# A change to a kernel

A Trainium2 kernel in raw Bass. Each change is traced through the code before it is run; then its result is given, and at the end why.

## The inputs

The reference program's inputs, by name, type and shape:

~~~text
x: float32 [1250, 768]
src: int32 [41250]
dst: int32 [41250]
L0_gnn_Wsrc: float32 [2, 768, 768]
L0_gnn_bsrc: float32 [2, 768]
L0_gnn_Wdst: float32 [2, 768, 768]
L0_gnn_bdst: float32 [2, 768]
L0_gnn_attn: float32 [2, 8, 96]
L0_gnn_ln_w: float32 [2, 768]
L0_gnn_ln_b: float32 [2, 768]
L0_gnn_on_w: float32 [768]
L0_gnn_on_b: float32 [768]
L0_mix_W_qkv: float32 [768, 2304]
L0_mix_b_qkv: float32 [2304]
L0_mix_W_out: float32 [768, 768]
L0_mix_b_out: float32 [768]
L0_ffn_in_weight: float32 [384, 768]
L0_ffn_in_bias: float32 [384]
L0_ffn_out_weight: float32 [384, 768]
~~~

## The kernel

This version passes the check below. Parts that the changes do not touch are left out, as marked.

~~~python
from contextlib import ExitStack, contextmanager
import concourse.bass as bass
from concourse import mybir
F32, BF16, I32 = mybir.dt.float32, mybir.dt.bfloat16, mybir.dt.int32
ALU, ACT, AX = mybir.AluOpType, mybir.ActivationFunctionType, mybir.AxisListType
P = 128
N, D, E = 1250, 768, 41250
LAYERS, H = 2, 8
HD = D // H
NT = -(-N // P)
FULL = N // P
LAST = N - FULL * P
KC = D // P
HALF = D // 2
DX = D + H
HALFX = DX // 2
HK = P // H
HW = HD + 1
HM = 4
HH = H // HM
G = 4
ME = G * P
TILE_BITS = 7
# ... lines 24 to 29 stand in the diff
NM = NG * UNROLL
NMX = NM + UNROLL
TG = UNROLL * G
T = NM * G
SPLIT = 3
SLOTS = NMX * G
COLS = SLOTS // P
SP_ROWS = SPLIT * S
BANK = 512
FAR = 1e30
TINY = 1e-30
# ... lines 41 to 47 left out
EP, ER = 125, E // 125
RAW = -(-E // ME) * ME
assert RAW <= E + ME and EP * ER == E and KC * HK == HD and TG * H == P and 2 * MIX_D == P and COLS * P == SLOTS and 1 << TILE_BITS == P and T >= TILES
class Link:
    def __init__(self, engine, sem, at=0):
        self.engine, self.sem, self.at = engine, sem, at
    def __call__(self, instruction):
        self.at = self.at + 1
        instruction.then_inc(self.sem, 1)
        self.engine.wait_ge(self.sem, self.at)
def allocator(nc, ctx):
    def sb(name, shape, dtype=F32):
        return ctx.enter_context(nc.sbuf_tensor(name, shape, dtype))
# ... lines 61 to 71 left out
def rows_of(ap, t):
    return ap[:, bass.ds(t, 1), :].rearrange("p o d -> p (o d)")
def over(ap, n):
    return ap.unsqueeze(1).broadcast_to([ap.shape[0], n, ap.shape[1]])
class Norm:
# ... lines 77 to 79 left out
        self.mean = sb(name + "_mean", [P, NT])
        self.dev = sb(name + "_dev", [P, NT, 4])
        self.var = sb(name + "_var", [P, NT])
        self.rstd = sb(name + "_rstd", [P, NT])
        self.work = sb(name + "_work", [P, NT])
        self.stats_done, self.var_ready, self.root_ready, self.order, self.applied = sems
# ... lines 86 to 91 left out
    def vector(self, dve, data, gain=None, offset=None):
# ... lines 93 to 98 left out
    def scales(self, dve):
        step = Link(dve, self.order)
        dve.wait_ge(self.stats_done, 2 * NT)
        groups = self.stats[:].rearrange("p (t h) (e k) -> p t (h e) k", h=2, k=3)
        means, spreads = groups[:, :, :, 1], groups[:, :, :, 2]
# ... lines 104 to 109 left out
        step(dve.tensor_scalar(self.var[:], self.var[:], 0.25, LN_EPS, ALU.mult, ALU.add))
        step(dve.scalar_tensor_tensor(self.var[:], self.work[:], 1.0 / D, self.var[:], ALU.mult, ALU.add))
        dve.sem_inc(self.var_ready, 1)
        dve.wait_ge(self.root_ready, 1)
        step(dve.reciprocal(self.rstd[:], self.rstd[:]))
        step(dve.tensor_tensor(self.work[:], self.rstd[:], self.rstd[:], ALU.mult))
        step(dve.tensor_tensor(self.work[:], self.work[:], self.var[:], ALU.mult))
# ... lines 117 to 131 stand in the diff
            nc, ["x_loaded", "pad_zero", "const_made", *Norm.names("norm0")]))
        norm = Norm(allocator(nc, ctx), "norm0", norm_sems)
        with nc.Block() as block:
            @block.sync
            def _(sp):
                sp.dma_start(nodes[:, 0:FULL, :], x[0:FULL * P, :].rearrange("(t p) d -> p t d", p=P)).then_inc(x_loaded, 16)
                sp.wait_ge(pad_zero, 1)
                sp.dma_start(nodes[0:LAST, FULL, :], x[FULL * P:N, :]).then_inc(x_loaded, 16)
            @block.gpsimd
            def _(pool):
# ... lines 142 to 145 left out
                pool.affine_select(out=head_mask[:], in_=head_mask[:], compare_op=ALU.is_ge, fill=0.0, base=0,
                                   pattern=[[-HK, H]], channel_multiplier=1).then_inc(made, 1)
                pool.wait_ge(made, 4)
                pool.affine_select(out=head_mask[:], in_=head_mask[:], compare_op=ALU.is_ge, fill=0.0, base=HK - 1,
                                   pattern=[[HK, H]], channel_multiplier=-1).then_inc(made, 1)
                pool.affine_select(out=ident[:], in_=ident[:], compare_op=ALU.not_equal, fill=1.0, base=0,
                                   pattern=[[-1, P]], channel_multiplier=1).then_inc(made, 1)
                pool.affine_select(out=row_valid[:], in_=row_valid[:], compare_op=ALU.is_ge, fill=0.0, base=N - 1,
                                   pattern=[[-P, NT]], channel_multiplier=-1).then_inc(made, 1)
                pool.iota(iota_p[:], [[0, 1]], base=0, channel_multiplier=1,
                          allow_small_or_imprecise_dtypes=True).then_inc(made, 1)
                for q in range(QS):
                    pool.wait_ge(made, 8 + q)
# ... lines 159 to 165 stand in the diff
                norm.scalar(act)
            @block.vector
            def _(dve):
                dve.memset(nodes[:, FULL, :], 0.0).then_inc(pad_zero, 1)
                dve.wait_ge(x_loaded, 32)
                norm.vector(dve, nodes)
def pad_and_check(src, dst, nc, src_pad, dst_pad, unsorted, **_):
    with ExitStack() as ctx:
        sb = allocator(nc, ctx)
        zeros = sb("pc_zeros", [1, ME], I32)
        here_i, next_i = sb("pc_here_i", [EP, ER], I32), sb("pc_next_i", [EP, ER], I32)
        here, after, falls = sb("pc_here", [EP, ER]), sb("pc_after", [EP, ER]), sb("pc_falls", [EP, ER])
        count, ones = sb("pc_count", [EP, 1]), sb("pc_ones", [EP, P])
        ps = ctx.enter_context(nc.psum_tensor("pc_ps", [P, 1], F32))
        made, loaded, padded, order, counted, summed = ctx.enter_context(signals(
# ... lines 181 to 213 left out
def sort_edges(src, dst, nc, iota_p, src_pad, dst_pad, unsorted, src_raw, dst_raw, **_):
    C = RAW // ME
    with nc.If(nc.values_load(unsorted[0:1, 0:1], min_val=0, max_val=E) > 0):
        with ExitStack() as ctx:
# ... lines 218 to 221 left out
            row_i, row, junk = sb("so_row_i", [P, ME], I32), sb("so_row", [P, ME]), sb("so_junk", [P, ME])
            part, below = sb("so_part", [P, NT]), sb("so_below", [P, NT])
# ... lines 224 to 227 left out
            ps = ctx.enter_context(nc.psum_tensor("so_ps", [P, G], F32))
            made, raw_stored, row_loaded, row_free, order, ready, placed, place_ready, ends_loaded, place_seen = ctx.enter_context(signals(
# ... lines 230 to 232 left out
            COUNT_STEPS, PLACE_STEPS = NT + 2, 5 * NT + 1
            with nc.Block() as block:
# ... lines 235 to 275 left out
                def _(pe):
                    with pe.Fori(0, C) as c:
                        pe.wait_ge(ready, c + 1)
                        pe.wait_ge(place_ready, c + 1)
                        for j in range(G):
                            for t in range(NT):
                                last = pe.matmul(ps[:, j:j + 1], same[:, t, j * P:(j + 1) * P], ones[:], start=t == 0, stop=t == NT - 1)
                        last.then_inc(placed, 1)
                @block.vector
                def _(dve):
# ... lines 286 to 292 left out
                    at = step.at
# ... lines 294 to 301 left out
                    at = at + C * COUNT_STEPS
# ... lines 303 to 315 left out
def index_edges(dst, nc, ident, iota_p, iota_row, src_index, dst_local, block_of, new_run, end_run,
                tile_flags, src_pad, dst_pad, local_rows, global_rows, block_list, **_):
    with ExitStack() as ctx:
        sb = allocator(nc, ctx)
        before = sb("ix_before", [1, 1])
        dst_i, dst_f, junk = sb("ix_dst_i", [EP, ER], I32), sb("ix_dst_f", [EP, ER]), sb("ix_junk", [EP, ER])
        count, ones = sb("ix_count", [EP, NS]), sb("ix_ones", [EP, P])
        start = sb("ix_start", [P, NS + 1])
        first = sb("ix_first", [P, NS + 1])
# ... lines 325 to 330 stand in the diff
        rows = sb("ix_rows", [P, COLS, 2, P])
        mask, glob, local = sb("ix_mask", [P, COLS, P]), sb("ix_glob", [P, COLS, P]), sb("ix_local", [P, COLS, P])
        local_b = sb("ix_local_b", [P, COLS, P], BF16)
        around = sb("ix_around", [P, NG, P + 2])
        edge_of = sb("ix_edge_of", [H, 4, T])
        ps = ctx.enter_context(nc.psum_tensor("ix_ps", [P, 3, BANK], F32))
# ... lines 337 to 340 left out
        gathered = nc.alloc_semaphore("ix_gathered")
        with nc.Block() as block:
# ... lines 343 to 377 left out
            def _(dve):
# ... lines 379 to 393 left out
                step(dve.tensor_tensor(size[:], start[:, 1:], start[:, 0:NS], ALU.subtract))
                step(dve.tensor_scalar(size[:], size[:], float(P - 1), None, ALU.add))
                step(dve.tensor_copy(size_i[:], size[:]))
                step(dve.tensor_scalar(size_i[:], size_i[:], TILE_BITS, None, ALU.arith_shift_right))
                step(dve.tensor_copy(size[:], size_i[:]))
                step(dve.tensor_tensor_scan(first[:, 1:], none[:], size[:], 0.0, ALU.add, ALU.add))
# ... lines 400 to 405 stand in the diff
                step(dve.tensor_tensor(step_to[:], step_to[:], start[:, 1:NS], ALU.add))
                step(dve.tensor_tensor(step_to[:], step_to[:], start[:, 0:NS - 1], ALU.subtract))
                step(dve.tensor_tensor(part[:], passed[:], over(step_to[:], COLS), ALU.mult))
                step(dve.tensor_reduce(base[:], part[:], AX.X, ALU.add))
                step(dve.tensor_scalar(shift[:], tile_no[:], float(P), None, ALU.mult))
                step(dve.tensor_tensor(base[:], base[:], shift[:], ALU.add))
# ... lines 412 to 443 left out
                step(dve.tensor_scalar(tile_flags[:], tile_flags[:], -FAR, None, ALU.mult))
def persistent(nc, sb):
    def dram(name, shape, dtype=F32):
        return nc.dram_tensor(name, shape, dtype).ap()
    return dict(
        nc=nc,
# ... lines 450 to 456 stand in the diff
        src_index=sb("src_index", [P, NMX, G], I32),
        dst_local=sb("dst_local", [P, NMX, G]),
        block_of=sb("block_of", [1, SLOTS], I32),
        new_run=sb("new_run", [P, NG, P]),
# ... lines 461 to 478 left out
RELUS = 4
def project(layer, Wsrc, bsrc, Wdst, bdst, attn, dst_rows, sems, nc, ident, nodes, table, msg_table, **_):
    with ExitStack() as ctx:
        sb = allocator(nc, ctx)
# ... lines 483 to 492 left out
        turned = ctx.enter_context(nc.psum_tensor("pr_turned", [P, 2 * BANK], F32))
# ... lines 494 to 503 left out
        MOVES = SPLIT * QS * 16
        with nc.Block() as block:
            @block.sync
            def _(sp):
                sp.dma_start(prod[:], attn.rearrange("l h d -> l (h d)")[bass.ds(layer, 1), :].broadcast_to([P, D])).then_inc(attn_loaded, 16)
                for s, b in enumerate((bsrc, bdst)):
                    sp.dma_start(bias[s][:], b[bass.ds(layer, 1), :].broadcast_to([P, D])).then_inc(bias_loaded, 16)
                for s, (w, loaded) in enumerate(((Wsrc, src_w_loaded), (Wdst, dst_w_loaded))):
                    sp.dma_start(weights[s][:], w.rearrange("l k n -> (l k) n")[bass.ds(layer * D, D), :]
                                 .rearrange("(c p) n -> p c n", p=P)).then_inc(loaded, 16)
                with sp.Fori(0, NT // 2) as i:
                    for b in range(2):
                        t = i * 2 + b
                        sp.wait_ge(row_ready, t + 1)
                        sp.dma_start(table[bass.ds(t * P, P), :], src_row[b][:]).then_inc(row_stored, 16)
                        sp.wait_ge(msg_ready, t + 1)
                        sp.dma_start(msg_table[bass.ds(t * P, P), :], msg_row[:].rearrange("p h d -> p (h d)")).then_inc(row_stored, 16)
                        sp.wait_ge(row_stored, 32 * t + 32)
                        sp.sem_inc(row_free, 1)
# ... lines 523 to 529 stand in the diff
            @block.scalar
            def _(act):
                act.wait_ge(attn_loaded, 16)
                act.activation(attn_lin[:].rearrange("p (c h k) -> p c h k", c=KC, h=H),
                               prod[:].rearrange("p (h c k) -> p c h k", c=KC, h=H), ACT.Copy, scale=SLOPE).then_inc(attn_ready, 1)
                def copy_node(t, b):
                    act.activation(node[b][:], rows_of(nodes, t), ACT.Copy).then_inc(node_ready, 1)
                def copy_turned(t, b):
                    act.wait_ge(turned_done, t + 1)
# ... lines 539 to 565 left out
            def _(pe):
                def turn(t, b):
                    pe.wait_ge(node_ready, t + 1)
                    pe.wait_ge(node_t_ready, t + 1)
                    for c in range(KC):
                        last = pe.transpose(turned[:, c * P:(c + 1) * P], node[b][:, c * P:(c + 1) * P], ident[:])
                    last.then_inc(turned_done, 1)
                def product(t, b, w, loaded, ps, taken, done):
                    pe.wait_ge(loaded, 16)
                    pe.wait_ge(taken, t + 1)
                    for half in range(2):
                        for c in range(KC):
                            last = pe.matmul(ps[:, half, 0:HALF], node_t[b][:, c, :],
# ... lines 579 to 597 left out
            def _(dve):
# ... lines 599 to 605 left out
                with dve.Fori(0, NT // 2) as i:
                    for b in range(2):
# ... lines 608 to 610 left out
                        for row, ps, offset, taken, done in ((src_row[b], src_ps, bias[0], src_taken, src_done),
                                                             (dst_row, dst_ps, bias[1], dst_taken, dst_done)):
                            dve.wait_ge(done, t + 1)
                            for half in range(2):
                                heads = slice(half * H // 2, (half + 1) * H // 2)
# ... lines 616 to 620 left out
                            if row is dst_row:
                                dve.sem_inc(split_ready, 1)
                            else:
                                dve.sem_inc(row_ready, 1)
                        for s in range(SPLIT - 1):
                            dve.wait_ge(split_done, 3 * t + s + 1)
# ... lines 627 to 637 stand in the diff
        rows = [sb(f"lg_rows{b}", [P, G, DX]) for b in range(UNROLL)]
        index = [sb(f"lg_index{b}", [P, G], I32) for b in range(UNROLL)]
        local = [sb(f"lg_local{b}", [SP_ROWS, ME], BF16) for b in range(2)]
# ... lines 641 to 652 stand in the diff
        sems += [*names, *local_loaded]
        with nc.Block() as block:
            @block.sync
            def _(sp):
                for h in range(H):
                    sp.dma_start(attn_col[h * HK:(h + 1) * HK, :], attn.rearrange("l h d -> (l h d)")[bass.ds(layer * D + h * HD, HD)]
                                 .rearrange("(c k) -> k c", k=HK), allow_slow_non_contiguous=True).then_inc(attn_loaded, 16)
                def load_local(m, b):
                    sp.wait_ge(local_free, m + 1)
                    sp.dma_start(local[b % 2][:], local_rows[bass.ds(m * ME, ME)].rearrange("(o e) -> o e", o=1).broadcast_to([SP_ROWS, ME])).then_inc(local_loaded[b % 2], 16)
# ... lines 663 to 669 stand in the diff
            @block.gpsimd
            def _(pool):
                def gather(m, b):
                    pool.wait_ge(index_ready, m + 1)
                    pool.sem_inc(index_seen, 1)
                    for j in range(G):
# ... lines 676 to 679 left out
                with pool.Fori(0, NG) as i:
                    for b in range(UNROLL):
                        gather(i * UNROLL + b + AHEAD, (b + AHEAD) % UNROLL)
                for b in range(UNROLL):
                    pool.wait_ge(gathered[b], landed(layer, b, NG + (b < AHEAD)))
            @block.scalar
            def _(act):
# ... lines 687 to 695 stand in the diff
                for m in range(AHEAD):
                    copy_index(m, m)
                bend(0, 0)
# ... lines 699 to 706 stand in the diff
                    pe.wait_ge(gathered[b], landed(layer, b, round + 1))
                    pe.wait_ge(place_ready, m + 1)
                    for c in range(KC):
                        pe.wait_ge(turned_relu, m * KC + c + 1)
                        for j in range(G):
                            pe.matmul(turned[c][:, j * P:(j + 1) * P], dst_rows[:, bass.ds(at[j], 1), c * P:(c + 1) * P].rearrange("p o d -> p (o d)"),
                                      place[b][:, j * P:(j + 1) * P], start=True, stop=False)
                            last = pe.matmul(turned[c][:, j * P:(j + 1) * P], rows[b][:, j, c * P:(c + 1) * P], ident[:],
# ... lines 715 to 737 stand in the diff
                    dve.wait_ge(local_loaded[b % 2], 16 * (pair + 1))
                    dve.tensor_scalar(place[b][:], local[b % 2][:], node_of[0:SP_ROWS], None, ALU.is_equal).then_inc(place_ready, 1)
# ... lines 740 to 755 stand in the diff
                    dve.tensor_tensor(out, products[b % 2][:, :, 0:H], rows[b][:, :, D:DX], ALU.add).then_inc(products_taken, 1)
                    dve.wait_ge(products_taken, m + 3)
                    dve.sem_inc(rows_free, 1)
                step = Link(dve, order)
                dve.wait_ge(attn_loaded, 16 * H)
# ... lines 761 to 777 stand in the diff
        turned, left, right = sb("sm_turned", [P, NG, P]), sb("sm_left", [P, NG, P]), sb("sm_right", [P, NG, P])
        tail, kept = sb("sm_tail", [P, 2, NG]), sb("sm_kept", [P, 2, NG])
        tail_t, carry_t = sb("sm_tail_t", [2 * NG, P]), sb("sm_carry_t", [2 * NG, P])
# ... lines 781 to 784 left out
        ps = ctx.enter_context(nc.psum_tensor("sm_ps", [P, QUADS, BANK], F32))
        ps_tail = ctx.enter_context(nc.psum_tensor("sm_ps_tail", [P, BANK], F32))
        ps_carry = ctx.enter_context(nc.psum_tensor("sm_ps_carry", [P, BANK], F32))
        (filled, taken, tails_ready, tail_done, tail_ready, tails_moved, runs_ready, carry_ready, carry_stored, carries_moved,
         carry_done, shifted, exps, back, order, written) = names = [nc.alloc_semaphore("sm_" + s) for s in (
# ... lines 790 to 797 left out
        with nc.Block() as block:
            @block.tensor
            def _(pe):
                for g in range(NG):
                    last = pe.transpose(ps[:, g // 4, g % 4 * P:(g % 4 + 1) * P], logits[:, g].rearrange("p h t -> p (h t)"), ident[:])
# ... lines 803 to 808 left out
                for g in range(NG):
                    if g % 4 == 0:
                        pe.wait_ge(exps, g // 4 + 1)
                    last = pe.transpose(ps[:, g // 4, g % 4 * P:(g % 4 + 1) * P], turned[:, g, :], ident[:])
# ... lines 813 to 876 left out
def sum_messages(layer, weights, sums, msg_table, src_index, dst_local, block_of, iota_row, sems, nc, **_):
    with ExitStack() as ctx:
        sb = allocator(nc, ctx)
# ... lines 880 to 883 left out
        total = [ctx.enter_context(nc.psum_tensor(f"ms_total{b}", [P, 2, BANK], F32)) for b in range(2)]
        (index_ready, index_seen, rows_free, place_ready, spread_ready, totalled, cleared, added) = names = [nc.alloc_semaphore("ms_" + s) for s in (
            "index_ready", "index_seen", "rows_free", "place_ready", "spread_ready", "totalled", "cleared", "added")]
        gathered = [nc.alloc_semaphore(f"ms_gathered{b}") for b in range(UNROLL)]
        sems += names
        def part(b, j):
            return total[b % 2][:, j // 2, j % 2 * HH * HW:(j % 2 + 1) * HH * HW]
        with nc.Block() as block:
# ... lines 892 to 909 left out
            def _(act):
                def copy_index(m, b):
                    act.wait_ge(rows_free, m + 1)
                    act.activation(index[b][:], rows_of(src_index, m), ACT.Copy).then_inc(index_ready, 1)
# ... lines 914 to 919 left out
            def _(pe):
                pe.sem_inc(rows_free, UNROLL)
                with pe.Fori(0, NG) as i:
                    for b in range(UNROLL):
# ... lines 924 to 927 left out
                        for j in range(G):
                            for h in range(H):
                                at = h // HM * HW
                                last = pe.matmul(part(b, j)[h % HM * S:(h % HM + 1) * S, at:at + HW], spread[b % 2][:, j, h, :],
                                                 rows[b][:, j, h * HW:(h + 1) * HW], start=True, stop=True)
                        last.then_inc(totalled, 1)
# ... lines 934 to 936 left out
            def _(dve):
                def prepare(m, i, b):
                    dve.tensor_tensor(place[b % 2][:], over(iota_row[:, 0:S], G),
                                      rows_of(dst_local, m).unsqueeze(2).broadcast_to([P, G, S]), ALU.is_equal).then_inc(place_ready, 1)
# ... lines 941 to 948 stand in the diff
                        dve.wait_ge(added, G * m + (j + 2 * G))
                        dve.tensor_tensor(into, part(b, j), into, ALU.add).then_inc(added, 1)
                dve.memset(sums[:], 0.0).then_inc(cleared, 1)
                dve.wait_ge(cleared, 1)
# ... lines 953 to 962 stand in the diff
    with ExitStack() as ctx:
# ... lines 964 to 1032 stand in the diff
    with nc.Fori(0, LAYERS) as layer:
        with ExitStack() as ctx:
            with ExitStack() as inner:
                dst_rows = inner.enter_context(nc.sbuf_tensor("dst_rows", [SP_ROWS, NS, DX], BF16, side="right"))
                project(layer, Wsrc, bsrc, Wdst, bdst, attn, dst_rows, sems, **k)
                logits = allocator(nc, ctx)("logits", [P, NG + 1, H, TG])
                spare = nc.alloc_semaphore("spare_cleared")
# ... lines 1040 to 1047 left out
            sums = allocator(nc, ctx)("sums", [P, NS, HH * HW])
# ... lines 1049 to 1055 left out
def mix(x, W_qkv, b_qkv, W_out, b_out, nc, ident, nodes, row_valid, x_mix, **_):
    W_KV = 2 * D
    with ExitStack() as ctx:
        sb = allocator(nc, ctx)
# ... lines 1060 to 1062 left out
        with ExitStack() as inner:
# ... lines 1064 to 1069 left out
            turned = inner.enter_context(nc.psum_tensor("mx_turned", [P, 2 * BANK], F32))
            key_ps = inner.enter_context(nc.psum_tensor("mx_key_ps", [P, 2, BANK], F32))
            value_ps = inner.enter_context(nc.psum_tensor("mx_value_ps", [P, 2, BANK], F32))
            kv_ps = inner.enter_context(nc.psum_tensor("mx_kv_ps", [P, 2, BANK], F32))
# ... lines 1074 to 1078 left out
            with nc.Block() as block:
# ... lines 1080 to 1111 left out
                def _(pe):
                    def turn(t, b):
                        pe.wait_ge(node_ready, t + 1)
                        pe.wait_ge(turned_free, t + 1)
                        for c in range(KC):
                            last = pe.transpose(turned[:, c * P:(c + 1) * P], node[b][:, c * P:(c + 1) * P], ident[:])
                        last.then_inc(turned_done, 1)
                    def product(t, b, s, ps, taken, done):
                        pe.wait_ge(taken, t + 1)
                        for half in range(2):
                            at = s * D + half * HALF
                            for c in range(KC):
                                last = pe.matmul(ps[:, half, 0:HALF], node_t[b][:, c, :], w[:, c, at:at + HALF],
# ... lines 1125 to 1195 left out
        with ExitStack() as inner:
# ... lines 1197 to 1203 left out
            q_ps, num_ps, den_ps = ([inner.enter_context(nc.psum_tensor(f"mx_{s}_ps{b}", [P, BANK], F32)) for b in range(2)]
# ... lines 1205 to 1209 left out
            CUTS = [(at, min(BANK, NT * P - at)) for at in range(0, NT * P, BANK)]
# ... lines 1211 to 1310 left out
        total = nodes_t[:].rearrange("p c n -> p (c n)").rearrange("p (t d) -> p t d", t=NT)
        with ExitStack() as inner:
# ... lines 1313 to 1316 left out
            ps = [inner.enter_context(nc.psum_tensor(f"mx_out_ps{b}", [P, 2, BANK], F32)) for b in range(2)]
# ... lines 1318 to 1367 left out
        sb = allocator(nc, ctx)
        norm_h, norm_y = (Norm(sb, name, ctx.enter_context(signals(nc, Norm.names(name)))) for name in ("norm2", "norm3"))
        gain, offset = sb("fi_gain", [P, D]), sb("fi_offset", [P, D])
# ... lines 1371 to 1492 left out
~~~

## The check

Each version is built for the chip and then run in the instruction-level simulator with its race detector on. The run must end, and the outputs must be finite and agree with the reference within bounds. A version can fail by a data race, a semaphore race, a deadlock, NaN or inf, wrong values, a read of memory that it has not written, or a refusal by the build. The simulator fills memory that was never written with NaN and refuses most reads of bytes that still belong to an earlier tile.

## Change 1, to the kernel above

~~~diff
--- before.py
+++ after.py
@@ -24,6 +24,7 @@
 UNROLL = 4
 S = 32
 QS = P // S
+QS_BITS = 2
 NS = NT * QS
 TILES = (E + NS * (P - 1)) // P
 NG = -(-TILES // (G * UNROLL))
@@ -117,15 +118,20 @@
         step(dve.tensor_scalar(self.work[:], self.work[:], -0.5, 1.5, ALU.mult, ALU.add))
         step(dve.tensor_tensor(self.rstd[:], self.rstd[:], self.work[:], ALU.mult))
     def apply(self, dve, data, gain, offset):
-        with dve.Fori(0, NT) as t:
-            row, mean, rstd = rows_of(data, t), self.mean[:, bass.ds(t, 1)], self.rstd[:, bass.ds(t, 1)]
-            if gain is None:
-                dve.tensor_scalar(row, row, mean, rstd, ALU.subtract, ALU.mult).then_inc(self.applied, 1)
-            else:
-                dve.scalar_tensor_tensor(row, row, mean, gain[:], ALU.subtract, ALU.mult).then_inc(self.applied, 1)
-                dve.wait_ge(self.applied, t * 2 + 1)
-                dve.scalar_tensor_tensor(row, row, rstd, offset[:], ALU.mult, ALU.add).then_inc(self.applied, 1)
-        dve.wait_ge(self.applied, NT if gain is None else 2 * NT)
+        if gain is None:
+            with dve.Fori(0, NT) as t:
+                dve.tensor_scalar(rows_of(data, t), rows_of(data, t), self.mean[:, bass.ds(t, 1)], self.rstd[:, bass.ds(t, 1)],
+                                  ALU.subtract, ALU.mult).then_inc(self.applied, 1)
+            dve.wait_ge(self.applied, NT)
+        else:
+            with dve.Fori(0, NT) as t:
+                dve.scalar_tensor_tensor(rows_of(data, t), rows_of(data, t), self.mean[:, bass.ds(t, 1)], gain[:],
+                                         ALU.subtract, ALU.mult).then_inc(self.applied, 1)
+            with dve.Fori(0, NT) as t:
+                dve.wait_ge(self.applied, t + 1)
+                dve.scalar_tensor_tensor(rows_of(data, t), rows_of(data, t), self.rstd[:, bass.ds(t, 1)], offset[:],
+                                         ALU.mult, ALU.add).then_inc(self.applied, 1)
+            dve.wait_ge(self.applied, 2 * NT)
 def load_and_norm(x, nc, nodes, ident, iota_p, node_of, iota_row, row_valid, head_mask, **_):
     with ExitStack() as ctx:
         x_loaded, pad_zero, made, *norm_sems = ctx.enter_context(signals(
@@ -159,7 +165,7 @@
                     pool.iota(node_of[q * S:(q + 1) * S], [[0, 1]], base=0, channel_multiplier=1,
                               allow_small_or_imprecise_dtypes=True).then_inc(made, 1)
                 pool.wait_ge(made, 8 + QS)
-                pool.iota(iota_row[:], [[1, ME]], base=0, channel_multiplier=0,
+                pool.iota(iota_row[:], [[1, P]], base=0, channel_multiplier=0,
                           allow_small_or_imprecise_dtypes=True).then_inc(made, 1)
             @block.scalar
             def _(act):
@@ -325,6 +331,7 @@
         size, size_i, none = sb("ix_size", [P, NS]), sb("ix_size_i", [P, NS], I32), sb("ix_none", [P, NS])
         tile_no, step_to = sb("ix_tile_no", [P, COLS]), sb("ix_step", [P, NS - 1])
         passed, part = sb("ix_passed", [P, COLS, NS - 1]), sb("ix_part", [P, COLS, NS - 1])
+        quarter = sb("ix_quarter", [P, COLS], I32)
         blk, blk_i, shift = sb("ix_blk", [P, COLS]), sb("ix_blk_i", [P, COLS], I32), sb("ix_shift", [P, COLS])
         base, base_i, valid, end = sb("ix_base", [P, COLS]), sb("ix_base_i", [P, COLS], I32), sb("ix_valid", [P, COLS]), sb("ix_end", [P, COLS])
         rows_i = sb("ix_rows_i", [P, COLS, 2, P], I32)
@@ -400,6 +407,10 @@
                 step(dve.tensor_tensor(passed[:], over(first[:, 1:NS], COLS), tile_no[:].unsqueeze(2).broadcast_to([P, COLS, NS - 1]), ALU.is_le))
                 step(dve.tensor_reduce(blk[:], passed[:], AX.X, ALU.add))
                 step(dve.tensor_copy(blk_i[:], blk[:]))
+                step(dve.tensor_scalar(quarter[:], blk_i[:], QS - 1, None, ALU.bitwise_and))
+                step(dve.tensor_scalar(blk_i[:], blk_i[:], QS_BITS, None, ALU.arith_shift_right))
+                step(dve.tensor_scalar(quarter[:], quarter[:], NT, None, ALU.mult))
+                step(dve.tensor_tensor(blk_i[:], blk_i[:], quarter[:], ALU.add))
                 dve.sem_inc(lists_made, 1)
                 step(dve.tensor_tensor(step_to[:], first[:, 1:NS], first[:, 0:NS - 1], ALU.subtract))
                 step(dve.tensor_scalar(step_to[:], step_to[:], float(-P), None, ALU.mult))
@@ -450,7 +461,7 @@
         ident=sb("ident", [P, P]),
         iota_p=sb("iota_p", [P, 1]),
         node_of=sb("node_of", [P, 1]),
-        iota_row=sb("iota_row", [P, ME]),
+        iota_row=sb("iota_row", [P, P]),
         nodes=sb("nodes", [P, NT, D]),
         head_mask=sb("head_mask", [P, H]),
         row_valid=sb("row_valid", [P, NT]),
@@ -523,7 +534,7 @@
                         sp.wait_ge(split_done, SPLIT * t + SPLIT)
                         for s in range(SPLIT):
                             for q in range(QS):
-                                sp.dma_start(dst_rows[s * S:(s + 1) * S, bass.ds(t * QS + q, 1), :].rearrange("p o d -> p (o d)"),
+                                sp.dma_start(dst_rows[s * S:(s + 1) * S, bass.ds(t + q * NT, 1), :].rearrange("p o d -> p (o d)"),
                                              parts[b][q * S:(q + 1) * S, s, :]).then_inc(parts_moved, 16)
                         sp.wait_ge(parts_moved, MOVES * t + MOVES)
                         sp.sem_inc(parts_free, 1)
@@ -627,11 +638,14 @@
                             step(dve.tensor_tensor(dst_row[:], dst_row[:], parts[b][:, s, :], ALU.subtract))
                             dve.sem_inc(split_ready, 1)
                         dve.wait_ge(split_done, 3 * t + 3)
-AHEAD = 2
+AHEAD = 3
+PLACES = 2
+SUMS = KC + 1
 def landed(layer, b, rounds):
     return 16 * G * (layer * (NG + (b < AHEAD)) + rounds)
-def blocks_of(nc, engine, block_of, m):
-    return nc.values_load_multi_w_load_instructions(block_of[0:1, bass.ds(m * G, G)], engines=(engine,), min_val=0, max_val=NS - 1)[1]
+def blocks_of(nc, engine, block_of, m, macros):
+    return nc.values_load_multi_w_load_instructions(block_of[0:1, bass.ds(m * G, macros * G)], engines=(engine,), min_val=0, max_val=NS - 1,
+                                                    skip_runtime_bounds_check_because="a count of the blocks before the last one")[1]
 def logits_of_edges(layer, table, attn, local_rows, src_index, block_of, node_of, ident, head_mask, dst_rows, logits, sems, nc, **_):
     with ExitStack() as ctx:
         sb = allocator(nc, ctx)
@@ -641,12 +655,13 @@
         place = [sb(f"lg_place{b}", [SP_ROWS, ME], BF16) for b in range(UNROLL)]
         relu = [sb(f"lg_relu{c}", [P, ME]) for c in range(RELUS)]
         total = [sb(f"lg_total{b}", [P, ME]) for b in range(2)]
+        sides = [sb(f"lg_side{b}", [P, ME]) for b in range(2)]
         attn_col = sb("lg_attn_col", [P, KC])
         turned = [ctx.enter_context(nc.psum_tensor(f"lg_turned{c}", [P, BANK], F32)) for c in range(KC)]
         products = [ctx.enter_context(nc.psum_tensor(f"lg_products{b}", [P, G, P], F32)) for b in range(2)]
-        (index_ready, index_seen, local_free, place_ready, turned_done, turned_relu, relu_taken, total_done, products_done, products_taken,
+        (index_ready, index_seen, local_free, place_ready, turned_done, turned_relu, weighed, products_done, products_taken,
          rows_free, order, attn_loaded, attn_ready) = names = [nc.alloc_semaphore("lg_" + s) for s in (
-             "index_ready", "index_seen", "local_free", "place_ready", "turned_done", "turned_relu", "relu_taken", "total_done", "products_done", "products_taken",
+             "index_ready", "index_seen", "local_free", "place_ready", "turned_done", "turned_relu", "weighed", "products_done", "products_taken",
              "rows_free", "order", "attn_loaded", "attn_ready")]
         gathered = [nc.alloc_semaphore(f"lg_gathered{b}") for b in range(UNROLL)]
         local_loaded = [nc.alloc_semaphore(f"lg_local_loaded{b}") for b in range(2)]
@@ -663,7 +678,7 @@
                 with sp.Fori(0, NG) as i:
                     for b in range(UNROLL):
                         load_local(i * UNROLL + b, b)
-                for b in range(AHEAD):
+                for b in range(PLACES):
                     load_local(NM + b, b)
                 for b in range(2):
                     sp.wait_ge(local_loaded[b], 16 * (NM // 2 + 1))
@@ -687,9 +702,12 @@
                 def copy_index(m, b):
                     act.wait_ge(rows_free, m + 1)
                     act.activation(index[b][:], rows_of(src_index, m), ACT.Copy).then_inc(index_ready, 1)
-                def bend(m, b):
+                def bend(m, b, ahead=None):
                     for c in range(KC):
-                        act.wait_ge(relu_taken, m * KC + c + 1)
+                        if c == KC // 2 and ahead is not None:
+                            copy_index(ahead, (b + AHEAD - 1) % UNROLL)
+                        before, last = (m, c - RELUS) if c >= RELUS else (m - 1, c + KC - RELUS)
+                        act.wait_ge(weighed, before * SUMS + (last + 1 + SUMS))
                         act.wait_ge(turned_done, m * KC + c + 1)
                         act.activation(relu[(b * KC + c) % RELUS][:], turned[c][:], ACT.Relu).then_inc(turned_relu, 1)
                 act.sem_inc(turned_relu, KC)
@@ -699,8 +717,7 @@
                 with act.Fori(0, NG) as i:
                     for b in range(UNROLL):
                         m = i * UNROLL + b
-                        copy_index(m + AHEAD, (b + AHEAD) % UNROLL)
-                        bend(m + 1, b + 1)
+                        bend(m + 1, b + 1, m + AHEAD)
             @block.tensor
             def _(pe):
                 def turn(m, b, round, at):
@@ -715,23 +732,22 @@
                                              is_transpose=True, start=False, stop=True)
                         last.then_inc(turned_done, 1)
                 def sum_heads(m, b, at):
-                    pe.wait_ge(total_done, m + 1)
+                    pe.wait_ge(weighed, (m + 2) * SUMS)
                     pe.wait_ge(products_taken, m + 1)
                     for j in range(G):
                         pe.matmul(products[b % 2][:, j, 0:H], total[b % 2][:, j * P:(j + 1) * P], head_mask[:], start=True, stop=False)
                         last = pe.matmul(products[b % 2][:, j, 0:H], place[b][:, j * P:(j + 1) * P],
                                          dst_rows[:, bass.ds(at[j], 1), D:DX].rearrange("p o d -> p (o d)"), start=False, stop=True)
                     last.then_inc(products_done, 1)
-                def load(m):
-                    return blocks_of(nc, mybir.EngineType.PE, block_of, m)
-                turn(0, 0, 0, load(0))
+                def load(m, macros):
+                    return blocks_of(nc, mybir.EngineType.PE, block_of, m, macros)
+                turn(0, 0, 0, load(0, 1))
                 with pe.Fori(0, NG) as i:
+                    at = load(i * UNROLL, UNROLL + 1)
                     for b in range(UNROLL):
                         m = i * UNROLL + b
-                        here = load(m)
-                        after = load(m + 1)
-                        turn(m + 1, (b + 1) % UNROLL, i + (b + 1) // UNROLL, after)
-                        sum_heads(m, b, here)
+                        turn(m + 1, (b + 1) % UNROLL, i + (b + 1) // UNROLL, at[(b + 1) * G:(b + 2) * G])
+                        sum_heads(m, b, at[b * G:(b + 1) * G])
             @block.vector
             def _(dve):
                 def build_place(m, b, pair):
@@ -740,16 +756,17 @@
                     dve.wait_ge(place_ready, m + 1)
                     dve.sem_inc(local_free, 1)
                 def weigh(m, b):
-                    step = Link(dve, order, m * KC + 1)
-                    into = total[b % 2]
                     for c in range(KC):
+                        into = sides[c % 2]
                         dve.wait_ge(turned_relu, (m + 1) * KC + c + 1)
-                        if c == 0:
-                            step(dve.tensor_scalar(into[:], relu[(b * KC + c) % RELUS][:], attn_col[:, c:c + 1], None, ALU.mult))
+                        if c < 2:
+                            dve.tensor_scalar(into[:], relu[(b * KC + c) % RELUS][:], attn_col[:, c:c + 1], None, ALU.mult).then_inc(weighed, 1)
                         else:
-                            step(dve.scalar_tensor_tensor(into[:], relu[(b * KC + c) % RELUS][:], attn_col[:, c:c + 1], into[:], ALU.mult, ALU.add))
-                        dve.sem_inc(relu_taken, 1)
-                    dve.sem_inc(total_done, 1)
+                            dve.wait_ge(weighed, m * SUMS + (c - 1 + SUMS))
+                            dve.scalar_tensor_tensor(into[:], relu[(b * KC + c) % RELUS][:], attn_col[:, c:c + 1], into[:], ALU.mult, ALU.add).then_inc(weighed, 1)
+                def join(m, b):
+                    dve.wait_ge(weighed, m * SUMS + (KC + SUMS))
+                    dve.tensor_tensor(total[b % 2][:], sides[0][:], sides[1][:], ALU.add).then_inc(weighed, 1)
                 def add_linear(m, i, b):
                     out = logits[:, bass.ds(i, 1), :, b * G:(b + 1) * G].rearrange("p o h j -> p j (o h)")
                     dve.wait_ge(products_done, m + 1)
@@ -761,17 +778,19 @@
                 step(dve.tensor_scalar(attn_col[:], attn_col[:], 1.0 - SLOPE, None, ALU.mult))
                 dve.sem_inc(local_free, 2)
                 dve.sem_inc(rows_free, UNROLL)
-                dve.sem_inc(relu_taken, RELUS)
+                dve.sem_inc(weighed, SUMS)
                 dve.sem_inc(products_taken, 2)
                 build_place(0, 0, 0)
                 build_place(1, 1, 0)
                 weigh(0, 0)
+                join(0, 0)
                 with dve.Fori(0, NG) as i:
                     for b in range(UNROLL):
                         m = i * UNROLL + b
                         build_place(m + 2, (b + 2) % UNROLL, i * 2 + (b + 2) // 2)
                         weigh(m + 1, (b + 1) % UNROLL)
                         add_linear(m, i, b)
+                        join(m + 1, (b + 1) % UNROLL)
 def softmax_weights(logits, ident, new_run, end_run, tile_flags, tails, carries, sems, nc, **_):
     with ExitStack() as ctx:
         sb = allocator(nc, ctx)
@@ -941,8 +960,7 @@
                     dve.wait_ge(place_ready, m + 1)
                     dve.tensor_tensor(spread[b % 2][:], place[b % 2][:].unsqueeze(2).broadcast_to([P, G, H, S]),
                                       weights_of(i, b).unsqueeze(3).broadcast_to([P, G, H, S]), ALU.mult).then_inc(spread_ready, 1)
-                def add_total(m, b):
-                    at = blocks_of(nc, mybir.EngineType.DVE, block_of, m)
+                def add_total(m, b, at):
                     dve.wait_ge(totalled, m + 1)
                     for j in range(G):
                         into = sums[:, bass.ds(at[j], 1), :].rearrange("p o d -> p (o d)")
@@ -953,10 +971,11 @@
                 dve.sem_inc(added, 2 * G)
                 prepare(0, 0, 0)
                 with dve.Fori(0, NG) as i:
+                    at = blocks_of(nc, mybir.EngineType.DVE, block_of, i * UNROLL, UNROLL)
                     for b in range(UNROLL):
                         m = i * UNROLL + b
                         prepare(m + 1, i + (b + 1) // UNROLL, (b + 1) % UNROLL)
-                        add_total(m, b)
+                        add_total(m, b, at[b * G:(b + 1) * G])
                 dve.wait_ge(added, G * (NM + 2))
                 dve.wait_ge(spread_ready, NM + 1)
 def end_layer(layer, sums, ln_w, ln_b, sems, nc, nodes, **_):
@@ -964,69 +983,65 @@
         sb = allocator(nc, ctx)
         norm = Norm(sb, "norm1", [nc.alloc_semaphore(s) for s in Norm.names("norm1")])
         gain, offset = sb("el_gain", [P, D]), sb("el_offset", [P, D])
-        mean = [sb(f"el_mean{b}", [P, QS, HH, HD]) for b in range(2)]
-        bend = [sb(f"el_bend{b}", [P, QS, HH, HD]) for b in range(2)]
+        bend = [sb(f"el_bend{b}", [P, NT // 2 * HH, HD]) for b in range(2)]
         moved = sb("el_moved", [P, NT, D])
         inverse = sb("el_inverse", [P, NS * HH])
-        loaded, order, mean_ready, below, exp_done, elu_done, rows_moved, mean_free = names = [nc.alloc_semaphore("el_" + s) for s in (
-            "loaded", "order", "mean_ready", "below", "exp_done", "elu_done", "rows_moved", "mean_free")]
+        loaded, order, mean_ready, below, exp_done, elu_done, rows_moved, added = names = [nc.alloc_semaphore("el_" + s) for s in (
+            "loaded", "order", "mean_ready", "below", "exp_done", "elu_done", "rows_moved", "added")]
         sems += [*names, norm.stats_done, norm.var_ready, norm.root_ready, norm.order, norm.applied]
-        MOVES = QS * HM * 16
+        UNITS, PART = 2 * QS, NT // 2
+        MOVES = HM * 16
+        heads = moved[:].rearrange("p t (g m d) -> p (t g) m d", g=HH, m=HM)
+        means = sums[:].rearrange("p s (g d) -> p (s g) d", g=HH)
+        def rows_at(u):
+            at = (u % QS * NT + u // QS * PART) * HH
+            return slice(at, at + PART * HH)
         with nc.Block() as block:
             @block.sync
             def _(sp):
                 sp.dma_start(gain[:], ln_w[bass.ds(layer, 1), :].broadcast_to([P, D])).then_inc(loaded, 16)
                 sp.dma_start(offset[:], ln_b[bass.ds(layer, 1), :].broadcast_to([P, D])).then_inc(loaded, 16)
-                heads = moved[:].rearrange("p t (g m d) -> p t g m d", g=HH, m=HM)
-                with sp.Fori(0, NT // 2) as i:
-                    for b in range(2):
-                        t = i * 2 + b
-                        sp.wait_ge(elu_done, t + 1)
-                        for m in range(HM):
-                            for q in range(QS):
-                                sp.dma_start(heads[q * S:(q + 1) * S, bass.ds(t, 1), :, m, :].rearrange("p o g d -> p (o g) d"),
-                                             mean[b][m * S:(m + 1) * S, q]).then_inc(rows_moved, 16)
-                        sp.wait_ge(rows_moved, MOVES * t + MOVES)
-                        sp.sem_inc(mean_free, 1)
+                for u in range(UNITS):
+                    q, at = u % QS, u // QS * PART * HH
+                    sp.wait_ge(elu_done, u + 3)
+                    for m in range(HM):
+                        sp.dma_start(heads[q * S:(q + 1) * S, at:at + PART * HH, m, :],
+                                     means[m * S:(m + 1) * S, rows_at(u), 0:HD]).then_inc(rows_moved, 16)
             @block.scalar
             def _(act):
-                with act.Fori(0, NT // 2) as i:
-                    for b in range(2):
-                        t = i * 2 + b
-                        act.wait_ge(mean_ready, t + 1)
-                        act.activation(bend[b][:], mean[b][:], ACT.Relu, scale=-1.0).then_inc(below, 1)
-                        act.wait_ge(below, t + 1)
-                        act.activation(bend[b][:], bend[b][:], ACT.Exp, scale=-1.0).then_inc(exp_done, 1)
+                for u in range(UNITS):
+                    act.wait_ge(mean_ready, u + 1)
+                    act.wait_ge(elu_done, u + 1)
+                    act.activation(bend[u % 2][:], means[:, rows_at(u), 0:HD], ACT.Relu, scale=-1.0).then_inc(below, 1)
+                    act.wait_ge(below, u + 1)
+                    act.activation(bend[u % 2][:], bend[u % 2][:], ACT.Exp, scale=-1.0).then_inc(exp_done, 1)
                 norm.scalar(act)
             @block.vector
             def _(dve):
                 step = Link(dve, order)
-                dve.sem_inc(mean_free, 2)
-                weight = sums[:].rearrange("p s (g d) -> p (s g) d", g=HH)[:, :, HD]
-                step(dve.tensor_scalar(inverse[:], weight, TINY, None, ALU.max))
+                step(dve.tensor_scalar(inverse[:], means[:, :, HD], TINY, None, ALU.max))
                 step(dve.reciprocal(inverse[:], inverse[:]))
-                def average(t, b):
-                    dve.wait_ge(mean_free, t + 1)
-                    dve.tensor_tensor(mean[b][:].rearrange("p q g d -> p (q g) d"),
-                                      sums[:, bass.ds(t * QS, QS), :].rearrange("p q (g d) -> p (q g) d", g=HH)[:, :, 0:HD],
-                                      inverse[:, bass.ds(t * QS * HH, QS * HH)].unsqueeze(2).broadcast_to([P, QS * HH, HD]), ALU.mult).then_inc(mean_ready, 1)
-                def elu(t, b):
-                    dve.wait_ge(exp_done, t + 1)
-                    dve.scalar_tensor_tensor(mean[b][:], mean[b][:], 0.0, bend[b][:], ALU.max, ALU.add).then_inc(elu_done, 1)
-                average(0, 0)
-                with dve.Fori(0, NT // 2 - 1) as i:
-                    for b in range(2):
-                        t = i * 2 + b
-                        average(t + 1, 1 - b)
-                        elu(t, b)
-                average(NT - 1, 1)
-                elu(NT - 2, 0)
-                elu(NT - 1, 1)
-                with dve.Fori(0, NT) as t:
-                    add_step = Link(dve, order, t + 2)
-                    dve.wait_ge(mean_free, t + 3)
-                    add_step(dve.scalar_tensor_tensor(rows_of(nodes, t), rows_of(moved, t), -1.0, rows_of(nodes, t), ALU.add, ALU.add))
+                def average(u):
+                    features = means[:, rows_at(u), 0:HD]
+                    dve.tensor_tensor(features, features, inverse[:, rows_at(u)].unsqueeze(2)
+                                      .broadcast_to([P, PART * HH, HD]), ALU.mult).then_inc(mean_ready, 1)
+                def elu(u):
+                    features = means[:, rows_at(u), 0:HD]
+                    dve.wait_ge(exp_done, u + 1)
+                    dve.scalar_tensor_tensor(features, features, 0.0, bend[u % 2][:], ALU.max, ALU.add).then_inc(elu_done, 1)
+                dve.sem_inc(elu_done, 2)
+                average(0)
+                average(1)
+                for u in range(UNITS):
+                    if u + 2 < UNITS:
+                        average(u + 2)
+                    elu(u)
+                for part in range(2):
+                    dve.wait_ge(rows_moved, (part + 1) * QS * MOVES)
+                    with dve.Fori(part * PART, (part + 1) * PART) as t:
+                        dve.scalar_tensor_tensor(rows_of(nodes, t), rows_of(moved, t), -1.0, rows_of(nodes, t), ALU.add, ALU.add).then_inc(added, 1)
                 dve.wait_ge(loaded, 32)
+                dve.wait_ge(added, NT)
                 norm.vector(dve, nodes, gain, offset)
 def attention_layers(Wsrc, bsrc, Wdst, bdst, attn, ln_w, ln_b, k):
     nc, sems = k["nc"], []
~~~

### Trace

1. Hunks in order.
 - `QS_BITS = 2`.
 - `Norm.apply`: the gain path becomes two loops over `applied`.
 - `iota_row` shrinks from 512 to 128 columns.
 - `index_edges`: `ix_quarter` [128,3] I32 and four integer steps on `blk_i`.
 - `project`: `dst_rows` index `t * QS + q` becomes `t + q * NT`.
 - `AHEAD` 2 to 3, new `PLACES`, `SUMS = 7`; `blocks_of` loads several macros.
 - `logits_of_edges`: `lg_side0/1` (2 KiB each); `weighed` replaces `relu_taken` and `total_done`; `copy_index` moves inside `bend`; `join` is new.
 - `sum_messages`: one block load per trip of the loop.
 - `end_layer`: the mean is formed in place in `sums`, in 8 units; `rows_moved`, `elu_done`, `added`.

2. Constants: NT=10, KC=6, NS=40, TILES=361, NG=23, NM=92, NMX=96, SLOTS=384, COLS=3.

3. Is the new block numbering consistent? `blk_i` becomes `(blk >> 2) + (blk & 3) * 10`. Block 0 gives 0, block 5 gives 11, block 39 gives 9+30=39, so it stays within 0..39. `project` stores part q of tile t at `t + q * NT`, and `rows_at` reads `sums` at `q*NT + t`. `base` is formed from `passed` and `step_to`, not from `blk_i`. Each new step is a `Link` step, so its result is waited for before the next, and all four precede `dve.sem_inc(lists_made, 1)`. `quarter` is written by the AND before it is read. The operations are VectorE integer ones on SBUF, with values small enough for exact fp32. This agrees.

4. Is 128 columns of `iota_row` enough? The iota writes all 128. The printed reader uses `iota_row[:, 0:S]`, 32 columns. The reads in `index_edges` are left out.

5. `apply`: loop one leaves `applied` at 10. Loop two at t waits for t+1, and its own increments follow all of loop one on the same queue. The Trainium skill's TensorE page states that VectorE is strict FIFO, so t+1 is first met by loop one's instruction t. At t=0 the value 1 is from row 0, at t=5 the value 6 from row 5, at t=9 the value 10 from row 9. The final wait is 20. Readers of `applied` in the final phase, if any, are left out.

6. Do the gathers agree with `landed`? Trips of the loop gather macros 3..94; `src_index` holds 96. With three gathered ahead, slots 0..2 get 24 rounds and slot 3 gets 23, which is `NG + (b < AHEAD)`. Inside `bend(m+1, b+1, m+3)` the index slot is (b+1+2)%4=(b+3)%4, the slot of macro m+3. `copy_index(m+3)` needs `rows_free >= m+4`; with 4 at the start that means `add_linear(m-1)` is done, the last user of that slot.

7. Can that wait close a cycle? ACT in the middle of `bend(m+1)` needs `add_linear(m-1)`, which needs `sum_heads(m-1)`, `weigh(m)`, `turn(m)` and `join(m-1)`. These depend on `bend(m)` and earlier gathers. `turn(m+1)` needs macro m+1's gather, whose index was copied in `bend(m-1)` or the preamble. At m=0 the needed 4 is the initial value. No cycle appears.

8. `weighed` starts at 7 and adds 6+1 per macro.
 - `bend` for c<4 waits 7m+c+3, exactly the end of macro m-1's product c+2, the previous user of that `relu` slot. For m=0 the values 3..6 are covered by 7.
 - For c=4 and 5 it waits 7m+8 and 7m+9, the ends of products 0 and 1 of macro m.
 - In `weigh`, c=2 waits 7m+8, which is c=0 done, so the read of `sides[0]` is ordered. c=5 waits 7m+11, c=3 done.
 - `join` waits 7m+13, all six products. `sum_heads(m)` waits 7m+14, `join(m)` done.
 The next `weigh` writes `sides[0]` after `build_place`, which waits on its own completion behind `join` on a FIFO engine. `total[(m+1)%2]` was last read by `sum_heads(m-1)`; `add_linear(m)`, before `join(m+1)`, has waited `products_done >= m+1`. The last trip m=91 ends with `join(92)`. This closes.

9. `PLACES = 2` keeps local loads 92 and 93, so the counts `NM // 2 + 1` hold. PE block loads span 20 slots; at i=22 they cover 352..371, under 384. DVE's last span is 352..367. The register budget for 20 live values is not shown. The logits phase grows by 4096-1536=2560 bytes; the full SBUF total cannot be formed because persistent buffers are left out.

10. `end_layer` shapes: `heads` merges t (stride 768) with g (stride 384), legal as 2*384=768. `means` merges s (194) with g (97). Unit 0 takes rows 0..9, unit 5 takes (10+5)*2=30..39, unit 7 takes 70..79. DMA source and destination are both [32,10,96]. Head g*4+m sits at m and g on both sides.

11. `end_layer` ELU ordering: `elu_done` starts at 2. ACT waits u+1 before reusing `bend[u % 2]`, which means `elu(u-2)` is done. `elu(u)` waits `exp_done >= u+1`, and SP waits u+3, exactly `elu(u)`. The in-place average touches columns 0..95 while the weight in column 96 went into `inverse` under two waited steps. These close.

12. Does `dve.wait_ge(rows_moved, (part + 1) * QS * MOVES)` identify the transfers of its part? MOVES is 4*16=64, so part 0 waits for 256 and part 1 for 512. Units 0..3 contribute 16 DMAs worth 256; units 4..7 contribute another 16 DMAs to the same `rows_moved`. SP's only wait between units is `sp.wait_ge(elu_done, u + 3)`; it never waits for `rows_moved` before issuing unit 4.

13. DVE runs all of `elu(0)`..`elu(7)` before its first `rows_moved` wait, so SP is released to issue all 32 DMAs. Suppose unit 3's last DMA has 8 of its 16 increments outstanding while a unit 4 DMA has contributed 8. The count is 256 although a strip of `moved` for tiles 0..4 is still being written. The Trainium skill's DMA page warns of this: with two DMAs in flight on one semaphore, a later one's early engine completions fill the count, and completion is not FIFO per issuing engine.

14. Could another wait order unit 4 behind unit 3's arrival? `elu_done` comes from DVE arithmetic on `sums`, which depends on ACT and DVE, not on the moves. The removed code had `sp.wait_ge(rows_moved, MOVES * t + MOVES)` after each tile, and that guard is gone. Nothing orders them. The wait for 512 is sound, being the total; the one for 256 can be met by different increments.

15. After that wait DVE reads `rows_of(moved, t)` for t=0..4, so the same hole also leaves the data read unordered. `added` reaches 10 and is waited for before `norm.vector`.

16. Weighing: the numbering, the gather depth and `weighed` hold. The fault is the intermediate wait for 256 on `rows_moved`, while units 4..7 may increment it. It is structural, present in layer 0, and met as a semaphore race; the read of `moved` is its consequence. Forecast: a semaphore race at that wait.

Verdict before the run: it fails with a semaphore race (chance of passing: 8 in 100).

### Result

The version failed with a semaphore race.

~~~text
SemaphoreRace: DVE (I-6461) waits for semaphore $104 el_rows_moved >= 256, which can be met by SP (I-6345) (incremented it to 16), SP (I-6346) (incremented it to 32), SP (I-6347) (incremented it to 48), SP (I-6348) (incremented it to 64), SP (I-6350) (incremented it to 80), SP (I-6351) (incremented it to 96), SP (I-6352) (incremented it to 112), SP (I-6353) (incremented it to 128), SP (I-6355) (incremented it to 144), SP (I-6356) (incremented it to 160), SP (I-6357) (incremented it to 176), SP (I-6358) (incremented it to 192), SP (I-6360) (incremented it to 208), SP (I-6361) (incremented it to 224), SP (I-6362) (incremented it to 240), SP (I-6363) (incremented it to 256) and also by SP (I-6355) (incremented it to 144), SP (I-6356) (incremented it to 160), SP (I-6357) (incremented it to 176), SP (I-6358) (incremented it to 192), SP (I-6360) (incremented it to 208), SP (I-6361) (incremente
~~~

## Trying a fix

Steps 12 to 14 found it: `el_rows_moved >= 256` is the DVE wait of part 0, and I-6345 to I-6363, ending at 256, are the 16 moves of units 0 to 3. The list of rival increments is cut. A semaphore per part keeps both parts in flight.

~~~diff
--- before.py
+++ after.py
@@ -987,6 +987,7 @@
         moved = sb("el_moved", [P, NT, D])
         inverse = sb("el_inverse", [P, NS * HH])
-        loaded, order, mean_ready, below, exp_done, elu_done, rows_moved, added = names = [nc.alloc_semaphore("el_" + s) for s in (
-            "loaded", "order", "mean_ready", "below", "exp_done", "elu_done", "rows_moved", "added")]
+        loaded, order, mean_ready, below, exp_done, elu_done, rows_moved, late_moved, added = names = [nc.alloc_semaphore("el_" + s) for s in (
+            "loaded", "order", "mean_ready", "below", "exp_done", "elu_done", "rows_moved", "late_moved", "added")]
+        arrived = (rows_moved, late_moved)
         sems += [*names, norm.stats_done, norm.var_ready, norm.root_ready, norm.order, norm.applied]
         UNITS, PART = 2 * QS, NT // 2
@@ -1007,5 +1008,5 @@
                     for m in range(HM):
                         sp.dma_start(heads[q * S:(q + 1) * S, at:at + PART * HH, m, :],
-                                     means[m * S:(m + 1) * S, rows_at(u), 0:HD]).then_inc(rows_moved, 16)
+                                     means[m * S:(m + 1) * S, rows_at(u), 0:HD]).then_inc(arrived[u // QS], 16)
             @block.scalar
             def _(act):
@@ -1038,5 +1039,5 @@
                     elu(u)
                 for part in range(2):
-                    dve.wait_ge(rows_moved, (part + 1) * QS * MOVES)
+                    dve.wait_ge(arrived[part], QS * MOVES)
                     with dve.Fori(part * PART, (part + 1) * PART) as t:
                         dve.scalar_tensor_tensor(rows_of(nodes, t), rows_of(moved, t), -1.0, rows_of(nodes, t), ALU.add, ALU.add).then_inc(added, 1)
~~~

Each semaphore now receives 16 moves of 16, exactly the 256 its wait asks for, so no later move can stand in for an outstanding one. The added semaphore replaces the one that `weighed` saved, and it joins `names`, so the layer's list in `sems` includes it. No memory is added. The remaining risk is a second fault behind this wait, in the two loops of `apply`, in later layers or in left-out readers. Chance of passing: 85 in 100.

The patched version passed the check.

The run confirms that one semaphore per part clears the reported race and that no further fault stops this check; the patched version was not run on a chip. The patch cures the fault: each wait now asks for the full total of its own semaphore. No order is added, so units 4 to 7 may still be issued while earlier moves are in flight. The price is one more semaphore.

## Why change 1 failed

An increment that a wait for DMA increments did not count is safe only when it is ordered after that wait or after the increments it counted; the later moves were ordered after neither. The DMA page of the Trainium skill gives the ground. Before the change, `sp.wait_ge(rows_moved, MOVES * t + MOVES)` held each tile's moves back until the earlier ones had landed. A chip could be harmed: `rows_of(moved, t)` could be read before a strip has landed. Not run on a chip.

The trace in hindsight. The forecast of the trace was right. Steps 12 to 14 decided it.

The ordering of `sides[0]` in step 8 rests on `build_place`: its instruction is queued after `join` on the same engine, and `dve.wait_ge(place_ready, m + 1)` waits for it to complete before the next `weigh` writes. The patched version keeps those lines, and the race detector raised nothing against them.

The pass settles the doubts over registers and space in step 9 for the build, and the left-out readers of `iota_row` and `applied` in steps 4 and 5 for the simulator.

To carry over. When a wait asks for a partial total of a DMA semaphore, check whether DMAs beyond that total can already be in flight on the same semaphore; if so, wait for the total of them all, give each part its own semaphore, or issue the later DMAs only after the counted ones have landed or after the wait.
